# A change to a kernel

A Trainium2 kernel in Tile. Each change is traced through the code before it is run; then its result is given, and at the end why.

## The inputs

From the reference program:

~~~python
kernel_name = 'mk_conv_preact_d2_conv_nchw96_9f5660'
~~~

The reference program's inputs, by name, type and shape:

~~~text
x: float32 [4, 96, 128, 128]
L0_conv_in_w: float32 [192, 96]
L0_conv_in_b: float32 [192]
L0_conv_dw_w: float32 [192, 1, 3, 3]
L0_conv_dw_b: float32 [192]
L0_conv_x_proj_weight: float32 [4, 8, 192]
L0_conv_dt_projs_weight: float32 [4, 192, 6]
L0_conv_dt_projs_bias: float32 [4, 192]
L0_conv_A_logs: float32 [768, 1]
L0_conv_Ds: float32 [768]
L0_conv_ln_w: float32 [192]
L0_conv_ln_b: float32 [192]
L0_conv_out_w: float32 [96, 192]
L0_conv_out_b: float32 [96]
L1_conv_w_conv2: float32 [96, 96, 3, 3]
L1_conv_aw1: float32 [96, 96, 3, 3]
L1_conv_aw2: float32 [96, 96, 3, 3]
L1_conv_aw3: float32 [96, 96, 3, 3]
L1_conv_w_full: float32 [96, 192, 1, 1]
L1_conv_b_full: float32 [96]
L1_conv_sc1: float32 []
L1_conv_sc2: float32 []
L1_conv_res_coef: float32 []
L1_conv_nc1: float32 []
L1_conv_nc2: float32 []
~~~

## The kernel

This version passes the check below. Parts that the changes do not touch are left out, as marked.

~~~python
import math
from contextlib import ExitStack
import concourse.bass as bass
import concourse.tile as tile
from concourse import mybir
from concourse.masks import make_identity
from concourse._compat import with_exitstack
F32 = mybir.dt.float32
BF16 = mybir.dt.bfloat16
AF = mybir.ActivationFunctionType
ALU = mybir.AluOpType
AX = mybir.AxisListType
PSUM = bass.MemoryType.PSUM
DRAM = bass.MemoryType.DRAM
C = 96
H = W = 128
L = H * W
CH = 512
NCH = L // CH
R = CH // W
RANK = 6
NK = 4
GN_EPS = 1e-5
LN_EPS = 1e-5
TOTAL = float(C * L)
KK = 9
PW = W + 1
# ... lines 28 to 35 stand in the diff
GROUP = 9
NG = H // GROUP
NSTRIP = (H + AR - 1) // AR
# ... lines 39 to 46 left out
SN = 1024
NS = L // SN
RS = SN // W
UW = 16
NU = W // UW
ZR = 8
HS = 8
# ... lines 54 to 84 left out
):
    nc = tc.nc
    NB = x.shape[0]
    const = ctx.enter_context(tc.tile_pool(name="const", bufs=1))
    small = ctx.enter_context(tc.tile_pool(name="small", bufs=2))
    dram = ctx.enter_context(tc.tile_pool(name="dram", bufs=2, space=DRAM))
    def load(src, name):
        t = const.tile(list(src.shape), F32, name=name, tag=name)
        nc.sync.dma_start(t, src)
        return t
    def load_inner(src, name, pool=const):
        t = pool.tile([128, 2] + list(src.shape[2:]), F32, name=name, tag=name)
        for p, j, c0, c1, at in ((0, 0, 0, 96, 0), (96, 1, 0, 32, 0), (0, 1, 32, 96, 1), (64, 1, 32, 96, 1)):
# ... lines 98 to 100 left out
    with tc.tile_pool(name="wx", bufs=1) as wx:
# ... lines 102 to 108 left out
        for _, ch, g, p, n in HALVES:
# ... lines 110 to 127 left out
        at = 32 * q + 16
# ... lines 129 to 135 left out
    zeros = filled(0.0, "zeros", PW + 4)
# ... lines 137 to 152 left out
    def combine(ps, stats, mat, name, mv=None):
# ... lines 154 to 157 left out
        p1 = bank(ps)[:n, 0:2]
        nc.tensor.matmul(p1, lhsT=mat, rhs=mv, start=True, stop=True)
        r = small.tile([n, 2], F32, name=name, tag=name)
        nc.vector.tensor_copy(r, p1)
        d2 = small.tile([n, 1], F32, name=f"d2{n}", tag=f"d2{n}")
        nc.vector.tensor_sub(d2, mv[:, 0:1], r[:, 0:1])
        nc.vector.tensor_mul(d2, d2, d2)
        p2 = bank(ps)[:n, 0:2]
# ... lines 166 to 182 left out
    def other_weights():
        wdt = const.tile([128, 3, NK, 128], BF16, name="wdt", tag="wdt")
        wbc = const.tile([128, 3, 2, 128], BF16, name="wbc", tag="wbc")
        outws = const.tile([C, 2, C], F32, name="outws", tag="outws")
        outbs = const.tile([C, 1], F32, name="outbs", tag="outbs")
        with (
            tc.tile_pool(name="w0", bufs=1, side="right") as w0,
            tc.tile_pool(name="ps0", bufs=1, space=PSUM, side="right") as ps0,
# ... lines 191 to 234 left out
        return ps.tile([128, CH], F32, name="bank", tag="bank")
    def part(ps, *shape):
        n = 1
        for d in shape[1:]:
            n *= d
        t = bank(ps)[: shape[0], :n]
        return t if len(shape) == 2 else t.rearrange("p (a b) -> p a b", b=shape[2])
# ... lines 242 to 269 left out
        before = {}
# ... lines 271 to 285 left out
        for _ in gen:
            pass
    def project_weights(pool):
        ws = []
# ... lines 290 to 330 left out
        stats = pool.tile([C, NCH, 6], F32, name="stats", tag="stats")
# ... lines 332 to 346 left out
        ws, taps = weights
        SP = ZR * PW + 2
        last = H // ZR - 1
        with tc.tile_pool(name="a2", bufs=2, side="left") as p2:
# ... lines 351 to 403 left out
                def f():
                    nc.scalar.activation(to, v, AF.Tanh)
                    later(lambda: nc.vector.scalar_tensor_tensor(
                        to, to, 1.0, v, ALU.add, ALU.mult
                    ))
# ... lines 409 to 557 left out
        nc.scalar.activation(dst, src, AF.Softplus, bias=bias)
    def ssm_scan(zb, xrows, yms, ready):
# ... lines 560 to 562 left out
        ):
# ... lines 564 to 590 left out
                xr = p1.tile([128, 2 * SN], BF16, name="xr", bufs=4)
# ... lines 592 to 772 left out
                if n % 2 == 0:
                    rows_in(n + 6)
                yield 2.6
# ... lines 776 to 782 stand in the diff
            rd = dram.tile([L], F32, name="rd")
            ys, sums_of, near, made = {}, {}, {}, {}
            def load_y(c):
                if c < NS:
                    ys[c] = p2.tile([C, 2, SN], F32, name="y", bufs=3)
                    nc.sync.dma_start(ys[c], ym[:, :, bass.ts(c, SN)])
# ... lines 789 to 792 left out
            def sums(c, j):
                sq, pm = sums_of[c]
                for g in range(4):
                    rhs = sq if g % 2 else ys[c][:, j]
                    nc.tensor.matmul(
                        pm[32 * g : 32 * g + 32],
                        lhsT=mean192[:, 0:32],
                        rhs=rhs[:, bass.ts(g // 2, CH)],
                        start=(j == 0),
                        stop=(j == 1),
                    )
                if j == 0:
                    squares(c, 1)
# ... lines 806 to 811 left out
            def inverse(c):
                m, q = made[c][:, 0], made[c][:, 1]
                nc.vector.tensor_mul(m, m, m)
                nc.vector.tensor_sub(q, q, m)
                nc.vector.tensor_scalar(q, q, 0.0, None, ALU.max)
            def roots(c):
# ... lines 818 to 825 stand in the diff
                nc.sync.dma_start(xr, xb[:, bass.ts(c, SN)])
                near[c] = xr, to
            def spread_out(c):
                xr, to = near[c]
                r = p2.tile([C, SN], F32, name="r")
                nc.gpsimd.dma_start(r, to.partition_broadcast(C))
                near[c] = xr, r
# ... lines 833 to 847 stand in the diff
            yield 2.0
            for c in range(NS + 2):
                new, old = c < NS, c - 2 if c >= 2 else None
                mid = c - 1 if 1 <= c <= NS else None
                if old is not None:
                    po = projected(old, 0)
# ... lines 854 to 868 left out
                if mid is not None:
                    xr = near[mid][0]
                    nc.scalar.activation(xr, xr, AF.Identity, bias=outbs)
                    spread_out(mid)
                yield 1.4
                if old is not None:
                    scaled(old, 1, po)
                    load_y(c + 1)
                if new:
# ... lines 878 to 884 stand in the diff
                yield 1.4
    def split_norm(xnew, x1d, x2d, stats, keep, cnt, ps, side, planes, vector):
        with ExitStack() as pools:
            p4 = pools.enter_context(tc.tile_pool(name="n4", bufs=3, side=side))
# ... lines 889 to 924 left out
                r = p2.tile([C, SN], F32, name="xr")
# ... lines 926 to 995 left out
            def stored(i, m, h):
                if planes:
                    return planes_of(
                        later, p2, h, RS, lambda pl: store_planes(nc.sync, m, i * RS, RS, pl),
                        vector=vector(i, m is x2d),
# ... lines 1001 to 1027 stand in the diff
                        )
                        later(lambda o=o, x=x, f=f, op=op: nc.vector.scalar_tensor_tensor(
                            o, x, thr, f, op, ALU.mult
                        ))
                    later(stored(i, m, h), 1 + 3 * side_ * planes)
                for _ in range(6 if planes else 1):
# ... lines 1034 to 1048 stand in the diff
        c1, c2 = 1.0 / (2.0 * (1.0 - a2)), 1.0 / (2.0 * a2 * (a2 - 1.0))
        nc.vector.tensor_scalar(wt[:, :, 0], v[:, :, 0], 1.0 / a2, None, ALU.mult)
        nc.vector.tensor_copy(wt[:, :, 5], v[:, :, 2])
        for i, f, c, x in ((1, 1.0, c1, c1), (3, a2, c2, c2 * AA)):
            nc.vector.scalar_tensor_tensor(s, v[:, :, 2], f, v[:, :, 0], ALU.mult, ALU.add)
            nc.vector.tensor_scalar(s, s, c, None, ALU.mult)
# ... lines 1055 to 1058 left out
    def pair_weights():
        four, nine, taps = [], [], []
        with tc.tile_pool(name="wq", bufs=2, side="right") as pw:
# ... lines 1062 to 1085 left out
    def stacked_weights(pool, wd, name, eng=nc.sync):
# ... lines 1087 to 1090 left out
        eng.dma_start(w1[0:96], wd[:, 0])
        eng.dma_start(w1[96:128], wd[0:32, 1])
        eng.dma_start(w2[0:64], wd[32:96, 1])
        eng.dma_start(w2[64:128], wd[0:64, 2])
# ... lines 1095 to 1100 stand in the diff
        n = wd.shape[3]
        w1 = pool.tile([128, NP, n], F32, name=f"{name}1", tag=f"{name}1")
        w2 = pool.tile([128, NP, n], F32, name=f"{name}2", tag=f"{name}2")
        w3 = pool.tile([128, 2, n], F32, name=f"{name}3", tag=f"{name}3")
        eng.dma_start(w1[0:96], wd[:, 0])
        eng.dma_start(w1[96:128], wd[64:96, 1])
        for h in (1, 2):
            eng.dma_start(w2[64 * h - 64 : 64 * h], wd[0:64, h])
        for j, of in enumerate((FOUR, TWO)):
            for i, p in of:
                eng.dma_start(w3[p : p + 32, j], wd[64:96, 2, i])
        return w1, w2, w3
    def padded(t, r):
        v = t[:, : r * PP].rearrange("p (h w) -> p h w", w=PP)
        nc.gpsimd.memset(v[:, :, W + 1 : PP], 0.0)
# ... lines 1116 to 1155 stand in the diff
    def pairs_of(ps):
        return ps.tile([128, 2, CH], F32, name="two", tag="two")
    def products(ps, jobs, ws, later, evac, threes=False, fill=()):
# ... lines 1159 to 1191 stand in the diff
                        rhs=rhs,
                        start=False,
                        stop=True,
                    )
        outer, sums = evac
        fill = iter(fill)
# ... lines 1198 to 1202 left out
        to = {0: a[:, 0], 5: a[:, 1]}
        for i, _ in TWO:
# ... lines 1205 to 1213 left out
        to = {1: a[:, 0], 3: a[:, 1], 2: b[:, 0], 4: b[:, 1]}
        for i, _ in FOUR:
# ... lines 1216 to 1220 left out
        sums(a, b)
        later.tick()
        yield 0.4 + 0.6 * share
# ... lines 1224 to 1229 stand in the diff
        def copy_of(x, name, bufs):
            t = pool.tile([128, 2, AR * TN], F32, name=name, bufs=bufs)[:m, :, :n]
            nc.scalar.copy(t, x[:m, :, :n])
            return t
        def outer(c):
            later(lambda: got.append(copy_of(c, "ends", 2)))
        def sums(a, b):
            def first():
                t = copy_of(a, "odd", 1)
                later(lambda: combined(t))
            def combined(t):
                w = pool.tile([128, 2, AR * TN], F32, name="wide", bufs=1)[:m, :, :n]
                ends, v = got[0], b[:m, :, :n]
                nc.vector.tensor_sub(w[:, 1], t[:, 1], v[:, 1])
                nc.vector.tensor_add(w[:, 0], t[:, 1], v[:, 1])
                nc.vector.tensor_sub(v[:, 1], t[:, 0], v[:, 0])
                nc.vector.tensor_add(v[:, 0], t[:, 0], v[:, 0])
                for k, j, f in ((1, 1, AA), (2, 0, AA * AA), (0, 0, 1.0), (3, 1, AA**3)):
                    if k == 0:
                        nc.vector.tensor_add(v, ends, v)
                    for p, e, o in parts:
                        nc.vector.scalar_tensor_tensor(
                            at(o, k), rows(w[p:e, j]), f, rows(v[p:e, j]), ALU.mult, ALU.add
                        )
                later(then)
            later(first)
# ... lines 1256 to 1278 left out
        def part(self, *shape):
            return part(self.ps, *shape)
# ... lines 1281 to 1377 left out
        def part(self, m, n):
            return pairs_of(self.ps)[:m, 0, :n]
        def both(self, s, g, ks, kept):
            k0, k1 = ks
            n = (k1 - k0) * C
            pk = pairs_of(self.ps)[: 2 * NV + 1, :, :n]
            t = self.pool.tile([2 * NV + 1, 2, 5 * C], F32, name="kt", tag="kt", bufs=2)
            slots = min(AR, H - s * AR + 1) // 3
            for m in (0, 1):
                kept[m] = t[:, m].rearrange("p (t o) -> p t o", o=C)
                for k in range(k0, k1):
                    kh, kw = divmod(k, 3)
                    o = (s % 2 * AR + kh * slots + 2 * g) * PW + kw
                    nc.tensor.transpose(
                        pk[:, m, (k - k0) * C : (k - k0 + 1) * C],
                        self.flat(m)[0:C, o : o + 6 * NV + 1 : 3],
                        ident,
                    )
            self.later(lambda: nc.scalar.activation(
                t[:, :, :n], pk, AF.Copy, scale=patches[0 : 2 * NV + 1]
            ))
            self.later.tick()
            yield 0.3 * (k1 - k0)
# ... lines 1401 to 1411 left out
        r0, r = r
        def f():
            if m:
                for i in range(v.shape[1]):
                    nc.vector.bn_stats(img.c2a[96:128, k + i], v[96:128, i])
                to = img.c2d[64:96, r0 * W : (r0 + r) * W]
            else:
                to = img.vd[64:96, (r0 + 1) * PW : (r0 + 1 + r) * PW]
            to = to.rearrange("c (h w) -> c h w", h=r)
            for i in range(v.shape[1]):
                nc.sync.dma_start(to[:, 3 * i : 3 * i + v.shape[2]], v[96:128, i])
        return f
    def first_64(img, m, t, parts, chunks, k):
        def f():
            if m:
                for p, e, v, _ in parts:
                    for i in range(v.shape[1]):
                        nc.vector.bn_stats(img.c2b[p:e, k + i], v[:, i])
            for q, (r0, r) in enumerate(chunks):
                if m:
                    to = img.c2d[0:64, r0 * W : (r0 + r) * W]
                else:
                    to = img.vd[0:64, (r0 + 1) * PW : (r0 + 1 + r) * PW]
                nc.sync.dma_start(to, t[64 * q : 64 * q + 64, : to.shape[1]])
# ... lines 1436 to 1478 left out
    def attention(img, ps):
        with (
            tc.tile_pool(name="d1", bufs=1, side="left") as p1,
            tc.tile_pool(name="d2", bufs=2, side="left") as p2,
        ):
            later = Later()
            chunks = strips_of(AR // 2)
            chunks = [(c[0][0], sum(r for _, r in c)) for c in chunks]
            todo = [(2, c) for c in chunks]
            if not img.mapped:
# ... lines 1489 to 1544 stand in the diff
                    hr = r // 2
# ... lines 1546 to 1577 stand in the diff
                                    nc.vector.bn_stats(
                                        img.c2b[:, 2 * s + i], oc[:, i * per * W : (i + 1) * per * W]
                                    )
                                for q in range(2):
                                    at = (r0 + q * hr) * W
                                    nc.sync.dma_start(
                                        img.c2d[0:64, at : at + hr * W],
                                        oc[64 * q : 64 * q + 64, : hr * W],
                                    )
                        else:
                            to = [
                                (64 * q, 64 * q + 64, vv[0:64, q * hr : (q + 1) * hr])
                                for q in range(2)
# ... lines 1591 to 1598 stand in the diff
                yield from taps.weights()
                ws = product_stack(p1, taps.wt, "wa", nc.scalar)
            else:
                ws = product_stack(p1, img.watd, "wa", nc.scalar)
            yield 3.0
# ... lines 1604 to 1620 stand in the diff
        img.mapped = True
        with (
            tc.tile_pool(name="g1", bufs=1, side="left") as p1,
            tc.tile_pool(name="g2", bufs=2, side="left") as p2,
            tc.tile_pool(name="g3", bufs=3, side="left") as p3,
        ):
            later = Later()
            ws = [stacked_weights(p1, wd, f"wn{i}") for i, wd in enumerate(nine)]
            todo = [(m, c) for s in strips_of(3) for m in (0, 1) for c in s]
            maps = (img.x1d, img.x2d)
            raw = {}
            def load(c):
                if c in raw or c >= len(todo):
                    return
                m, (r0, r) = todo[c]
                n = r * PW + 1
                tiles = []
                for i, parts in enumerate(STACK):
                    y = p3.tile([128 if i < 2 else C, 3 * PW + 4], F32, name=f"y{i}")
                    for p, c0, c1, dh, d in parts:
                        at = (r0 + dh) * PW + d
                        nc.sync.dma_start(y[p : p + c1 - c0, :n], maps[m][c0:c1, at : at + n])
                    tiles.append(y)
                raw[c] = tiles
# ... lines 1645 to 1676 left out
            def lift(rows):
                for _ in range(4 if rows < H else H // LR):
                    a = lifted[0]
                    if img.lifts is None or a + LR > rows:
                        return
                    lifted[0] = a + LR
                    h = img.lifts.tile([C, LR * PP + 4], F32, name="lift")
                    to = padded(h, LR)
# ... lines 1685 to 1693 stand in the diff
            yield from lift(H)
            yield from taps.weights()
            nc.scalar.dma_start(img.watd, taps.wt)
    def attn_output(img, ps, side):
        keep = img.keep
        up, low, thr, scale, shift = (keep[n] for n in ("up", "low", "thr", "scale", "shift"))
        ob = out[img.b].rearrange("c h w -> c (h w)")
        with (
            tc.tile_pool(name="f1", bufs=1, side=side) as p1,
            tc.tile_pool(name="f3", bufs=2, side=side) as p3,
        ):
            so, _ = combine(ps, img.ost.rearrange("p c s -> p (c s)"), mean96, "so")
            ro = col("ro")
            rsqrt(ro, so[:, 1:2])
            n = NSTRIP
            mva, mvb = (p1.tile([128, 2], F32, name=f"mv_{i}") for i in "ab")
            for mv, st, p, e, k in (
                (mva, img.c2a, 96, 128, 4 * n - 1 if img.mapped else 3 * n),
                (mvb, img.c2b, 0, 64, 2 * n - (not img.mapped)),
                (mvb, img.c2b, 64, 128, 2 * n - 1),
            ):
                v = st[p:e, :k].rearrange("p c s -> p (c s)")
                nc.vector.bn_aggr(mv[p:e], v)
            halves = ((mva[96:128], m96[96:128]), (mvb, mrows[img.mapped]))
            def over(n):
                pt = bank(ps)[:, 0:n]
                for i, (mv, mat) in enumerate(halves):
# ... lines 1721 to 1749 left out
            for t in range(NS):
# ... lines 1751 to 1753 left out
                x1 = p3.tile([C, SN], F32, name="x1")
# ... lines 1755 to 1761 left out
                nc.vector.scalar_tensor_tensor(e, xx, thr, e, ALU.is_gt, ALU.mult)
                nc.vector.scalar_tensor_tensor(e, xx, low[:, 0:1], e, ALU.mult, ALU.add)
                for h in range(2):
                    sl = bass.ts(h, CH)
# ... lines 1766 to 1774 stand in the diff
            self.xnew = dram.tile([C, L], F32, name="xnew", bufs=3)
            self.x1p, self.x2p, self.vp = planes[b % 2]
            self.x1d, self.x2d, self.vd = maps if b == 0 else (None, None, None)
            self.stats = istats[b % 2].tile([C, NCH, 6], F32, name="xstats", tag="xstats")
# ... lines 1779 to 1782 left out
        def begin(self):
            self.c2d, self.od = (dram.tile([C, L], F32, name=n) for n in ("c2d", "od"))
            n = NSTRIP
            self.c2a, self.c2b, self.ost = (
                istats[self.b % 2].tile([p, k, 6], F32, name=m, tag=m)
# ... lines 1788 to 1794 stand in the diff
                self.xnew, *halves, self.stats, self.keep, self.cnt, ps, side, self.b > 0, vector
            )
        def attend(self, ps):
            yield from attention(self, ps)
        def close(self, ps, side):
            yield from attn_output(self, ps, side)
    npair = NB // 2
    zb, yms = (
        [dram.tile(shape, F32, name=f"{n}{p}", tag=f"{n}{p}", bufs=1) for p in range(npair)]
        for n, shape in (("zb", [2, 2 * C, NU, H, UW]), ("yms", [2, 2 * C, L]))
    )
    xrows = [
        dram.tile([2, 2, 3 * RANK + 6, L], BF16, name=f"xrows{b}", tag=f"xrows{b}", bufs=1)
# ... lines 1808 to 1823 left out
    last = ssm_scan(zb, xrows, yms, ready)
    with tc.tile_pool(name="wp", bufs=1, side="left") as wp:
        stats = {}
        stats[0], run = image_stats(0, wp)
        weights = project_weights(wp)
        with tc.tile_pool(name="a0", bufs=8, side="right") as p2:
            drain(run(p2, 8, nc.sync))
# ... lines 1831 to 1853 left out
    istats = [ctx.enter_context(tc.tile_pool(name="istats0", bufs=1, side="left"))]
    imgs = {0: Image(0)}
# ... lines 1856 to 1861 left out
    drain(last)
    in_order(first)
    istats.append(ctx.enter_context(tc.tile_pool(name="istats1", bufs=1, side="right")))
    psr = ctx.enter_context(tc.tile_pool(name="psr", bufs=2, space=PSUM, side="right"))
    imgs[1] = Image(1)
    lifting = ExitStack()
# ... lines 1868 to 1874 stand in the diff
    early.close()
    const = ctx.enter_context(tc.tile_pool(name="const2", bufs=1, side="left"))
    wful = load(w_full, "wful")
    m96 = filled(1.0 / C, "m96", 128, 128)
    mrows = []
    for i, rows in enumerate((H // 2, H // 2 + 1)):
        mrows.append(const.tile([128, 128], F32, name=f"mrows{i}", tag=f"mrows{i}"))
# ... lines 1882 to 1885 left out
    pairs = []
    for b in range(NB):
        after = []
        if b:
            imgs[b].begin()
# ... lines 1891 to 1897 stand in the diff
        if not pairs:
            next(left)
            pairs.extend(product_stack(wp, wd, f"wd{i}") for i, wd in enumerate(four))
# ... lines 1901 to 1904 left out
    drain(imgs[NB - 1].close(psr, "right"))
# ... lines 1906 to 1918 left out
    for at, k in ((0, 0), (8, 2), (32, 1), (40, 3)):
# ... lines 1920 to 1969 left out
~~~

## The check

Each version is built for the chip and then run in the instruction-level simulator with its race detector on. The run must end, and the outputs must be finite and agree with the reference within bounds. A version can fail by a data race, a semaphore race, a deadlock, NaN or inf, wrong values, a read of memory that it has not written, or a refusal by the build. The simulator fills memory that was never written with NaN and refuses most reads of bytes that still belong to an earlier tile. Tile gives a tile its slot at its first write; tiles of one tag take their slots in the order in which the code first writes them, while other ready work may be reordered; a deadlock over slots is found when the kernel is built. The race detector takes semaphore waits and drains, with what follows from them, as order. Queue order serves between TensorE's matmuls and transposes, except in the row-tile case below; on another engine it does not order a compute instruction's write after an earlier compute instruction's read, whatever the distance. It also counts as data races, when nothing orders them, two engines on one PSUM bank and 32-partition quadrant, reads included; two matmuls from different row tiles of one tiling mode into one bank and quadrant; and two Pool instructions in which different Q7 cores both read or both write the same 16 partitions, the cores being counted from each operand's start partition. A wait on an engine's compute instruction covers its earlier compute instructions. Most reads of SBUF or PSUM bytes last written under another tensor's name are refused, padding included.

## Change 1, to the kernel above

~~~diff
--- before.py
+++ after.py
@@ -28,8 +28,8 @@
 TW = 4
 NP = TW + 2
 TN = W // TW
-PT = TN + 1
-PP = PT * TW
+PB = TN + 1
+PP = PB * TW
 AA = 2.0
 AR = 12
 LR = 4
@@ -776,7 +776,7 @@
             store()
             into_y(total - 1)
             store()
-    def ssm_output(b, yms, xnew, stats, ps, side):
+    def ssm_output(b, yms, xnew, stats, ps, side, turned):
         with tc.tile_pool(name="c2", bufs=2, side=side) as p2:
             xb = x[b].rearrange("c h w -> c (h w)")
             ym = yms.rearrange("(j p) l -> p j l", j=2)
@@ -818,8 +818,15 @@
                 q = made[c][:, 1]
                 nc.scalar.activation(q, q, AF.Sqrt, bias=eps[0:RS])
             def back(c):
-                q = made.pop(c)[:, 1]
-                nc.vector.reciprocal(q, q)
+                m, q = (made[c][:, i] for i in range(2))
+                made.pop(c)
+                if turned:
+                    nc.vector.reciprocal(
+                        m.rearrange("p (j t) -> p t j", j=TW), q.rearrange("p (t j) -> p t j", j=TW)
+                    )
+                    q = m
+                else:
+                    nc.vector.reciprocal(q, q)
                 to = rd[bass.ts(c, SN)]
                 nc.gpsimd.dma_start(to.rearrange("(p f) -> p f", f=W), q)
                 xr = p2.tile([C, SN], F32, name="xr")
@@ -833,15 +840,23 @@
             def projected(c, h):
                 po = part(ps, C, CH)
                 for j in range(2):
+                    rhs, to = ys[c][:, j, bass.ts(h, CH)], po
+                    if turned:
+                        rhs = turned_view(rhs)
+                        to = po.rearrange("p (h j t) -> p h j t", t=TN, j=TW)
                     nc.tensor.matmul(
-                        po, lhsT=outws[:, j], rhs=ys[c][:, j, bass.ts(h, CH)],
-                        start=(j == 0), stop=(j == 1),
+                        to, lhsT=outws[:, j], rhs=rhs, start=(j == 0), stop=(j == 1)
                     )
                 return po
             def scaled(c, h, po):
                 xr, r = (t[:, bass.ts(h, CH)] for t in near[c])
                 nc.vector.tensor_mul(r, po, r)
-                nc.gpsimd.tensor_add(xr, r, xr)
+                if turned:
+                    v = r.rearrange("p (h j t) -> p h j t", t=TN, j=TW)
+                    nc.gpsimd.tensor_add(v, v, turned_view(xr))
+                    xr = r
+                else:
+                    nc.gpsimd.tensor_add(xr, r, xr)
                 nc.vector.bn_stats(stats[:, 2 * c + h], xr)
             for c in range(3):
                 load_y(c)
@@ -878,7 +893,7 @@
                     sums(c, 1)
                 yield 1.4
                 if old is not None:
-                    nc.sync.dma_start(xnew[:, bass.ts(old, SN)], near.pop(old)[0])
+                    nc.sync.dma_start(xnew[:, bass.ts(old, SN)], near.pop(old)[turned])
                 yield 1.4
                 if new:
                     rows(c)
@@ -1001,27 +1016,30 @@
                     )
                 at = (i * RS + 1) * PW
                 return lambda: nc.scalar.dma_start(m[:, at : at + RS * PW], h)
-            half = [dict(name=f"half{j}") for j in range(2)]
-            if planes:
-                half = [dict(name="half")] * 2
+            half = [p2.tile([C, RS * PP], F32, name=f"half{j}", bufs=1) for j in range(2)] if planes else []
+            for h in half:
+                nc.gpsimd.memset(h.rearrange("p (a b) -> p a b", b=PB)[:, :, TN:PB], 0.0)
             for i in range(NS):
                 y = ahead.pop(0)
                 piece(i + 3)
-                v = y.rearrange("p (h w) -> p h w", w=W)
                 for side_, m in ((0, x1d), (1, x2d)):
-                    n = RS * PP + 4 if planes else RS * PW
-                    h = p2.tile([C, n], F32, **half[side_])
+                    op = ALU.is_le if side_ else ALU.is_gt
                     if planes:
-                        to = padded(h, RS)
+                        h = half[side_]
+                        v, to = (
+                            t.rearrange("p (a b) -> p a b", b=b)[:, :, 0:TN]
+                            for t, b in ((y, TN), (h, PB))
+                        )
+                        k, parts = TW * R, 2
                     else:
+                        h = p2.tile([C, RS * PW], F32, name=f"half{side_}")
                         hv = h.rearrange("p (h w) -> p h w", w=PW)
                         nc.gpsimd.memset(hv[:, :, 0:1], 0.0)
-                        to = hv[:, :, 1:PW]
-                    op = ALU.is_le if side_ else ALU.is_gt
-                    for a in range(0, RS, R) if planes else (0,):
-                        r = R if planes else RS
-                        x, o = v[:, a : a + r], to[:, a : a + r]
-                        f = part(ps, C, R, W) if planes else o
+                        v, to = y.rearrange("p (h w) -> p h w", w=W), hv[:, :, 1:PW]
+                        k, parts = RS, 1
+                    for a in range(0, k * parts, k):
+                        x, o = v[:, a : a + k], to[:, a : a + k]
+                        f = part(ps, C, k, TN) if planes else o
                         nc.scalar.activation(
                             f, x, AF.Identity,
                             scale=scale[:, side_ : side_ + 1], bias=shift[:, side_ : side_ + 1],
@@ -1034,15 +1052,17 @@
                     later.tick()
                     yield 2.5 if planes else 3.5
             later.flush()
+    def turned_view(v):
+        return v.rearrange("p (h t j) -> p h j t", t=TN, j=TW)
     def new_map(name):
         m = dram.tile([C, (H + 2) * PW + 4], F32, name=name, tag=name, bufs=1)
         nc.sync.dma_start(m[:, 0:PW], zeros[:, 0:PW])
         nc.sync.dma_start(m[:, (H + 1) * PW :], zeros[:, 0 : PW + 4])
         return m
     def new_planes(name):
-        m = dram.tile([C, NP, H + 3, PT], F32, name=name, tag=name, bufs=1)
+        m = dram.tile([C, NP, H + 3, TN], F32, name=name, tag=name, bufs=1)
         for h in (0, H + 1, H + 2):
-            nc.sync.dma_start(m[:, :, h], zeros[:, 0:PT].unsqueeze(1).to_broadcast([C, NP, PT]))
+            nc.sync.dma_start(m[:, :, h], zeros[:, 0:TN].unsqueeze(1).to_broadcast([C, NP, TN]))
         return m
     def products_weights(wt, v, s):
         a2 = AA * AA
@@ -1095,6 +1115,9 @@
         for i in range(k):
             eng.dma_start(w3[32 * i : 32 * i + 32], wd[64:96, 2, i])
         return w1, w2, w3
+    PAIRS = ((0, 5), (1, 3), (2, 4))
+    PAIR = {i: k for k, pair in enumerate(PAIRS) for i in pair}
+    SLOT = {i: pair.index(i) for pair in PAIRS for i in pair}
     FOUR = ((1, 0), (3, 32), (2, 64), (4, 96))
     TWO = ((0, 64), (5, 96))
     def product_stack(pool, wd, name, eng=nc.sync):
@@ -1116,40 +1139,81 @@
         nc.gpsimd.memset(v[:, :, 0:1], 0.0)
         nc.gpsimd.memset(t[:, r * PP :], 0.0)
         return v[:, :, 1 : W + 1]
-    def planes_of(later, pool, t, r, then, most=RS, vector=False, bufs=2):
-        a2, n = AA * AA, r * PT
-        def by_k(t, k, n=2):
-            return t[:, k : k + r * PP].rearrange("p (t k) -> p k t", k=TW)[:, 0:n]
-        def tile(name, k, bufs=None):
-            return pool.tile([C, k, most * PT], F32, name=name, bufs=bufs)[:, :, :n]
+    def planes_of(later, pool, t, r, then, most=RS, vector=False, bufs=2, p=C):
+        a2 = AA * AA
+        v = t[:, : r * PP].rearrange("p (h x) -> p h x", x=PP)
+        def made():
+            f = pool.tile([p, most, 6 * TN + 4], F32, name="diff", bufs=1)[:, :r]
+            pl = pool.tile([p, NP, most * TN], F32, name="pl", bufs=bufs)[:, :, : r * TN]
+            at, out = 0, []
+            for n in (2 * PB, 2 * TN, 2 * PB):
+                out.append(f[:, :, at : at + n])
+                at += n
+            return out, pl
+        def sums(eng, mid, outer, pl):
+            f1, f2 = mid[:, :, 0:TN], mid[:, :, PB : PB + TN]
+            f3, f0 = outer[:, :, 0:TN], outer[:, :, TN:]
+            for i, op, x, y in (
+                (1, eng.tensor_add, f2, f1), (2, eng.tensor_sub, f2, f1),
+                (0, eng.tensor_sub, f2, f0), (5, eng.tensor_sub, f3, f1),
+            ):
+                op(pl[:, i].rearrange("p (h t) -> p h t", t=TN), x, y)
         def at_once():
-            df, eo, pl = tile("df", TW, 1), tile("eo", 2, 1), tile("pl", NP, bufs)
+            (mid, outer, df), pl = made()
             stt = nc.vector.scalar_tensor_tensor
-            nc.vector.tensor_sub(df, by_k(t, 2, TW), by_k(t, 0, TW))
-            stt(eo, by_k(t, 1), -a2, by_k(t, 3), ALU.mult, ALU.add)
-            nc.vector.tensor_add(pl[:, 1], eo[:, 1], eo[:, 0])
-            nc.vector.tensor_sub(pl[:, 2], eo[:, 1], eo[:, 0])
-            stt(pl[:, 0:NP:5], df[:, 0:2], -a2, df[:, 2:4], ALU.mult, ALU.add)
+            stt(mid, v[:, :, : 2 * PB], -a2, v[:, :, 2 * PB :], ALU.mult, ALU.add)
+            stt(
+                outer, v[:, :, 2 * PB : 2 * PB + 2 * TN], -a2, v[:, :, 1 : 1 + 2 * TN],
+                ALU.mult, ALU.add,
+            )
+            nc.vector.tensor_sub(df, v[:, :, 2 * PB :], v[:, :, : 2 * PB])
             for i, f in ((3, AA), (4, -AA)):
-                stt(pl[:, i], df[:, 1], f, df[:, 2], ALU.mult, ALU.add)
+                stt(
+                    pl[:, i].rearrange("p (h t) -> p h t", t=TN),
+                    df[:, :, 0:TN], f, df[:, :, PB : PB + TN], ALU.mult, ALU.add,
+                )
+            sums(nc.vector, mid, outer, pl)
             later(lambda: then(pl))
         def scaled():
-            x4 = pool.tile([C, most * PP], F32, name="x4", bufs=bufs)[:, : r * PP]
-            x2 = tile("x2", 2, bufs)
+            x4 = pool.tile([p, most * PP], F32, name="x4", bufs=bufs)[:, : r * PP]
+            x2 = pool.tile([p, most, 2, PB], F32, name="x2", bufs=1)[:, :r]
             nc.scalar.mul(x4, t[:, : r * PP], a2)
-            nc.scalar.mul(x2, by_k(t, 1, TW)[:, 0:TW:2], AA)
-            later(lambda: differences(x4, x2))
+            nc.scalar.mul(x2, v.rearrange("p h (k b) -> p h k b", b=PB)[:, :, 0:TW:2], AA)
+            later(lambda: differences(x4.rearrange("p (h x) -> p h x", x=PP), x2))
         def differences(x4, x2):
-            f, pl = tile("df", TW, 1), tile("pl", NP, bufs)
-            nc.gpsimd.tensor_sub(f, by_k(t, 2, TW), by_k(x4, 0, TW))
-            nc.gpsimd.tensor_sub(x2[:, 0], x2[:, 1], x2[:, 0])
-            nc.gpsimd.tensor_sub(x2[:, 1], by_k(t, 4)[:, 0], by_k(t, 2)[:, 0])
-            for i, x in ((3, x2), (1, f[:, 1:3])):
-                nc.gpsimd.tensor_add(pl[:, i], x[:, 1], x[:, 0])
-                nc.gpsimd.tensor_sub(pl[:, i + 1], x[:, 1], x[:, 0])
-            nc.gpsimd.tensor_sub(pl[:, 0:NP:5], f[:, 2:4], f[:, 0:2])
+            (mid, outer, df), pl = made()
+            d1, d2 = df[:, :, 0:TN], df[:, :, PB : PB + TN]
+            sub, add = nc.gpsimd.tensor_sub, nc.gpsimd.tensor_add
+            sub(mid, v[:, :, 2 * PB :], x4[:, :, : 2 * PB])
+            sub(outer, v[:, :, 1 : 1 + 2 * TN], x4[:, :, 2 * PB : 2 * PB + 2 * TN])
+            sub(d2, v[:, :, 3 * PB : 3 * PB + TN], v[:, :, PB : PB + TN])
+            sub(d1, x2[:, :, 1, 0:TN], x2[:, :, 0, 0:TN])
+            for i, op in ((3, add), (4, sub)):
+                op(pl[:, i].rearrange("p (h t) -> p h t", t=TN), d2, d1)
+            sums(nc.gpsimd, mid, outer, pl)
             later(lambda: then(pl), 2)
         return at_once if vector else scaled
+    def pixel_planes(later, pool, t, r, then):
+        v = t[:, : r * PP].rearrange("p (h x) -> p h x", x=PP)
+        def x(k):
+            return v[:, :, k : k + W - TW + 1 : TW]
+        def made():
+            f = pool.tile([C, 6, r, TN], F32, name="diff", bufs=1)
+            pl = pool.tile([C, NP, r * TN], F32, name="pl")
+            stt = nc.vector.scalar_tensor_tensor
+            for k in range(TW):
+                stt(f[:, k], x(k), -AA * AA, x(k + 2), ALU.mult, ALU.add)
+            for k in (1, 2):
+                nc.vector.tensor_sub(f[:, 3 + k], x(k + 2), x(k))
+            to = [pl[:, i].rearrange("p (h t) -> p h t", t=TN) for i in range(NP)]
+            nc.vector.tensor_sub(to[0], f[:, 2], f[:, 0])
+            nc.vector.tensor_sub(to[5], f[:, 3], f[:, 1])
+            nc.vector.tensor_add(to[1], f[:, 2], f[:, 1])
+            nc.vector.tensor_sub(to[2], f[:, 2], f[:, 1])
+            for i, a in ((3, AA), (4, -AA)):
+                stt(to[i], f[:, 4], a, f[:, 5], ALU.mult, ALU.add)
+            later(lambda: then(pl))
+        return made
     def store_planes(eng, m, r0, r, pl):
         to = m[:, :, r0 + 1 : r0 + 1 + r].rearrange("c i h t -> c i (h t)")
         eng.dma_start(to, pl)
@@ -1159,33 +1223,32 @@
         w1, w2, w3 = ws
         share = sum(r * (e - p) for p, e, _, _, _, r in jobs) / (128.0 * AR)
         def tiles(v, o, r):
-            v = v[:, o * PT : (o + r) * PT]
+            v = v[:, o * TN : (o + r) * TN]
             if threes:
-                v = v.rearrange("p (i q t) -> p q i t", q=3, t=PT)
-                return v[:, :, :, 0:TN]
-            return v.rearrange("p (h t) -> p h t", t=PT)[:, :, 0:TN]
+                return v.rearrange("p (i q t) -> p q i t", q=3, t=TN)
+            return v
         def of(to, r):
             to = to[:, : r * TN]
             if threes:
                 return to.rearrange("p (q i t) -> p q i t", q=3, t=TN)
-            return to.rearrange("p (h t) -> p h t", t=TN)
+            return to
         def main(to, i):
             for k, w in enumerate((w1, w2)):
                 for p, e, c, t, o, r in jobs:
                     nc.tensor.matmul(
                         of(to[p:e], r),
                         lhsT=w[:, i, c : c + e - p],
-                        rhs=tiles(t[k][:, i], o, r),
+                        rhs=tiles(t[k][PAIR[i]][:, SLOT[i]], o, r),
                         start=(k == 0),
                         stop=False,
                     )
         def rest(j, group, to):
             for i, q in group:
-                for p, e, c, (ya, _, yc), o, r in jobs:
+                for p, e, c, (ya, _, (yc,)), o, r in jobs:
                     if q < 64:
                         rhs = tiles(yc[q : q + 32], o, r)
                     else:
-                        rhs = tiles(ya[q : q + 32, i], o + (2 if q == 64 else 1), r)
+                        rhs = tiles(ya[PAIR[i]][q : q + 32, SLOT[i]], o + (2 if q == 64 else 1), r)
                     nc.tensor.matmul(
                         of(to[i][p:e], r),
                         lhsT=w3[q : q + 32, j, c : c + e - p],
@@ -1224,6 +1287,8 @@
     def outputs(pool, m, n, parts, later, then):
         got = []
         def at(v, k):
+            if len(v.shape) == 4:
+                return v[:, :, k]
             return v.rearrange("p h (t k) -> p h t k", k=TW)[:, :, :, k]
         def rows(v):
             return v.rearrange("p (h t) -> p h t", t=TN)
@@ -1489,56 +1554,67 @@
                 todo = [(m, c) for c in chunks for m in (0, 1)] + todo
             maps = (img.x1p, img.x2p, img.vp)
             raw, cols = {}, {}
-            def load(c):
-                if c < len(todo):
-                    m, (r0, r) = todo[c]
-                    r = (r + 2) // 3 * 3
-                    ya = p2.tile([128, NP, (AR + 2) * PT], F32, name="ya")
-                    yc = p2.tile([64, AR * PT], F32, name="yc")
-                    for p, e, c0, h, k in ((0, 96, 0, 0, 2), (96, 128, 64, 1, 1)):
-                        to = ya[p:e, :, : (r + k) * PT]
-                        src = maps[m][c0 : c0 + e - p, :, r0 + h : r0 + h + r + k]
-                        nc.sync.dma_start(to, src.rearrange("c i h t -> c i (h t)"))
+            def load(c, k):
+                if c >= len(todo):
+                    return
+                m, (r0, r) = todo[c]
+                r = (r + 2) // 3 * 3
+                i0, i1 = PAIRS[k]
+                pair = slice(i0, i1 + 1, i1 - i0)
+                ya = p2.tile([128, 2, (AR + 2) * TN], F32, name="ya", bufs=8)
+                for p, e, c0, h, n in ((0, 96, 0, 0, 2), (96, 128, 64, 1, 1)):
+                    src = maps[m][c0 : c0 + e - p, pair, r0 + h : r0 + h + r + n]
+                    nc.sync.dma_start(
+                        ya[p:e, :, : (r + n) * TN], src.rearrange("c i h t -> c i (h t)")
+                    )
+                raw.setdefault(c, ([], []))[0].append(ya)
+                if k == 1:
+                    yc = p2.tile([64, AR * TN], F32, name="yc")
                     for i, p in FOUR[:2]:
                         src = maps[m][64:96, i, r0 + 2 : r0 + 2 + r]
                         nc.sync.dma_start(
-                            yc[p : p + 32, : r * PT], src.rearrange("c h t -> c (h t)")
+                            yc[p : p + 32, : r * TN], src.rearrange("c h t -> c (h t)")
                         )
-                    raw[c] = ya, yc
+                    raw[c][1].append(yc)
             def turn(c):
                 if c >= len(todo):
-                    return []
-                n = (todo[c][1][1] + 2) // 3 * 3 * PT
-                ya, yc = raw.pop(c)
-                yb = p2.tile([128, NP, AR * PT], F32, name="yb")
+                    return [None] * 6
+                n = (todo[c][1][1] + 2) // 3 * 3 * TN
+                yb = []
+                ya, yc = raw[c]
                 cols[c] = ya, yb, yc
-                def copy(h, i):
+                def copy(h, k):
+                    if h == 1:
+                        yb.append(p2.tile([128, 2, AR * TN], F32, name="yb", bufs=4))
                     nc.scalar.copy(
-                        yb[64 * h - 64 : 64 * h, i, :n], ya[0:64, i, h * PT : h * PT + n]
+                        yb[k][64 * h - 64 : 64 * h, :, :n], ya[k][0:64, :, h * TN : h * TN + n]
                     )
-                return [
-                    lambda h=h, i=i: copy(h, i)
-                    for i in (slice(0, NP, 5), slice(1, 4, 2), slice(2, 5, 2))
-                    for h in (1, 2)
-                ]
-            load(0)
-            load(1)
+                return [lambda h=h, k=k: copy(h, k) for k in range(3) for h in (1, 2)]
+            def both(*fs):
+                return lambda: [f() for f in fs if f]
+            def loading(c, k):
+                return lambda: load(c, k)
+            for c in (0, 1):
+                for k in range(3):
+                    load(c, k)
             for f in turn(0):
                 f()
             c = 0
-            own = p1.tile([C, AR * PP + 4], F32, name="own")
+            own = p1.tile([128, AR * PP], F32, name="own")
             if not img.mapped:
                 taps = PairTaps(ps, later, p1)
-                vt = own
-                vv = padded(vt, AR)
+                nc.gpsimd.memset(own, 0.0)
+                last = own[64:96, : AR * W]
+                vv = own.rearrange("p (h j b) -> p h j b", j=TW, b=PB)[:, :, :, 0:TN]
                 def value_out(r0, r):
                     def f():
                         hr = r // 2
                         for i, a in enumerate((0, hr)):
+                            def then(pl, a=a):
+                                store_planes(nc.sync, img.vp[0:64], r0 + a, hr, pl[0:64])
+                                store_planes(nc.sync, img.vp[64:96], r0 + a, hr, pl[96:128])
                             later(planes_of(
-                                later, p2, vt[:, a * PP :], hr,
-                                lambda pl, a=a: store_planes(nc.sync, img.vp, r0 + a, hr, pl),
-                                AR // 2, bufs=1,
+                                later, p2, own[:, a * PP :], hr, then, AR // 2, bufs=1, p=128
                             ), 3 * i)
                     return f
                 for s, (r0, r) in enumerate(chunks):
@@ -1546,32 +1622,39 @@
                     for m in (0, 1):
                         fill = turn(c + 1)
                         t = cols.pop(c)
+                        raw.pop(c)
                         r3 = (r + 2) // 3 * 3
                         to = taps.rings[m][:, s % 2, :r3]
                         def first_out(m=m, r0=r0, r=r, r3=r3, to=to):
-                            v = to[96:128, :, 0:W].rearrange("p (q i) w -> p q i w", q=3)
-                            if not m:
-                                nc.scalar.copy(
-                                    vv[64:96, :r3].rearrange("p (i q) w -> p q i w", q=3), v
+                            v = to[96:128, :, 0:W].rearrange("p (q i) (t j) -> p q i j t", q=3, j=TW)
+                            if m:
+                                x = to[96:128, :, 0:W]
+                                for q in range(0, r, 4):
+                                    k = min(4, r - q)
+                                    nc.vector.bn_stats(img.c2a[96:128, 3 * (r0 // AR) + q // 4], x[:, q : q + k])
+                                d = last.rearrange("p (h j t) -> p h j t", j=TW, t=TN)
+                            else:
+                                d = vv[96:128]
+                            for q in range(3):
+                                nc.gpsimd.tensor_copy(d[:, q:r3:3], v[:, q])
+                            if m:
+                                nc.sync.dma_start(
+                                    img.c2d[64:96, r0 * W : (r0 + r) * W], last[:, : r * W]
                                 )
-                                return
-                            od = img.c2d[64:96].rearrange("c (h w) -> c h w", w=W)
-                            for q in range(3):
-                                x = v[:, q, : (r - q + 2) // 3]
-                                nc.vector.bn_stats(img.c2a[96:128, 3 * (r0 // AR) + q], x)
-                                nc.sync.dma_start(od[:, r0 + q : r0 + r : 3], x)
                         evac = outputs(
                             p2, 128, r3 * TN, [(0, 128, to[:, :, 0:W])], later, first_out
                         )
                         yield from products(
                             ps, [(0, 128, 0, t, 0, r3)], pairs[m], later, evac, True,
-                            [None, None] + fill[:4],
+                            [
+                                both(fill[0], loading(c + 2, 0)), fill[1], None, loading(c + 2, 1)
+                            ],
                         )
                         yield from taps.some(1 if m else 2)
                         jobs = [(64 * q, 64 * q + 64, 128, t, q * hr, hr) for q in range(2)]
                         if m:
                             oc = p2.tile([128, AR // 2 * W], F32, name="oc", bufs=1)
-                            to = [(0, 128, oc[:, : hr * W].rearrange("p (h w) -> p h w", w=W))]
+                            to = [(0, 128, oc[:, : hr * W].rearrange("p (h j t) -> p h j t", j=TW, t=TN))]
                             def then(oc=oc, s=s, r0=r0, hr=hr):
                                 per = 3 if hr % 4 else 4
                                 for i in range(hr // per):
@@ -1591,8 +1674,9 @@
                             ]
                             then = value_out(r0, r)
                         evac = outputs(p2, 128, hr * TN, to, later, then)
-                        yield from products(ps, jobs, pairs[m], later, evac, fill=fill[4:])
-                        load(c + 2)
+                        yield from products(ps, jobs, pairs[m], later, evac, fill=[
+                            None, None, both(fill[2], loading(c + 2, 2)), *fill[3:]
+                        ])
                         c += 1
                         yield from taps.some(1 if m else 2)
                     taps.complete(s, min(r, 3 * NV - r0))
@@ -1604,17 +1688,25 @@
             for i, (r0, r) in enumerate(chunks):
                 fill = turn(c + 1)
                 t = cols.pop(c)
-                oc = own[:, : AR * W]
+                raw.pop(c)
+                oc = own[0:C, : AR * W]
                 def out(oc=oc, r0=r0, r=r):
                     for a in range(0, r, 4):
                         nc.vector.bn_stats(
                             img.ost[:, (r0 + a) // 4], oc[:, a * W : (a + 4) * W]
                         )
                     nc.sync.dma_start(img.od[:, r0 * W : (r0 + r) * W], oc[:, : r * W])
-                to = [(0, C, oc[:, : r * W].rearrange("p (h w) -> p h w", w=W))]
+                v = oc[:, : r * W]
+                if img.mapped:
+                    v = v.rearrange("p (h w) -> p h w", w=W)
+                else:
+                    v = v.rearrange("p (h j t) -> p h j t", j=TW, t=TN)
+                to = [(0, C, v)]
                 evac = outputs(p2, C, r * TN, to, later, out)
-                yield from products(ps, [(0, C, 0, t, 0, r)], ws, later, evac, fill=fill)
-                load(c + 2)
+                yield from products(ps, [(0, C, 0, t, 0, r)], ws, later, evac, fill=[
+                    both(fill[0], loading(c + 2, 0)), fill[1], both(fill[2], loading(c + 2, 1)),
+                    fill[3], both(fill[4], loading(c + 2, 2)), fill[5],
+                ])
                 c += 1
             later.flush()
     def direct_maps(img, ps):
@@ -1685,9 +1777,8 @@
                     src = img.vd[:, (a + 1) * PW : (a + LR + 1) * PW]
                     src = src.rearrange("c (h w) -> c h w", w=PW)
                     nc.sync.dma_start(to, src[:, :, 1:PW])
-                    later(planes_of(
-                        later, img.lifts, h, LR, lambda pl, a=a: store_planes(nc.sync, img.vp, a, LR, pl),
-                        LR, True,
+                    later(pixel_planes(
+                        later, img.lifts, h, LR, lambda pl, a=a: store_planes(nc.sync, img.vp, a, LR, pl)
                     ), 2)
                     yield 1.2
             yield from pair_sets(img, taps, later, p2, 3, inputs, convolve, lift)
@@ -1766,9 +1857,19 @@
                     pf = part(ps, C, CH)
                     nc.tensor.matmul(pf, lhsT=w1, rhs=o[:, sl], start=True, stop=False)
                     nc.tensor.matmul(pf, lhsT=w2, rhs=c2[:, sl], start=False, stop=True)
-                    nc.vector.scalar_tensor_tensor(e[:, sl], pf, lb, e[:, sl], ALU.add, ALU.add)
+                    if img.mapped:
+                        nc.vector.scalar_tensor_tensor(x1[:, sl], pf, lb, e[:, sl], ALU.add, ALU.add)
+                    else:
+                        for a in range(0, CH, W):
+                            px, pe, po = (
+                                v[:, a : a + W].rearrange("p (j t) -> p j t", j=TW)
+                                if i < 2
+                                else v[:, a : a + W].rearrange("p (t j) -> p j t", j=TW)
+                                for i, v in enumerate((pf, e[:, sl], x1[:, sl]))
+                            )
+                            nc.vector.scalar_tensor_tensor(po, px, lb, pe, ALU.add, ALU.add)
                     yield 2.6
-                nc.sync.dma_start(ob[:, bass.ts(t, SN)], e)
+                nc.sync.dma_start(ob[:, bass.ts(t, SN)], x1)
     class Image:
         def __init__(self, b):
             self.b = b
@@ -1788,7 +1889,7 @@
                 for m, p, k in (("c2a", 128, 4 * n), ("c2b", 128, 2 * n), ("ost", C, H // 4))
             )
         def norm(self, yms, ps, side):
-            yield from ssm_output(self.b, yms, self.xnew, self.stats, ps, side)
+            yield from ssm_output(self.b, yms, self.xnew, self.stats, ps, side, self.b > 0)
         def split(self, ps, side, vector=lambda i, second: False):
             halves = (self.x1p, self.x2p) if self.b else (self.x1d, self.x2d)
             yield from split_norm(
@@ -1868,7 +1969,7 @@
     imgs[0].lifts = lifting.enter_context(tc.tile_pool(name="lifts", bufs=2, side="right"))
     light = chain(
         imgs[1].norm(yms[0][1], psr, "right"),
-        imgs[1].split(psr, "right", lambda i, second: second or i % 2 > 0),
+        imgs[1].split(psr, "right", lambda i, second: second),
     )
     co_run(left, light, 1.0)
     drain(left)
@@ -1891,7 +1992,7 @@
             if b + 1 < NB:
                 imgs[b + 1] = Image(b + 1)
                 after.append(imgs[b + 1].norm(yms[(b + 1) // 2][(b + 1) % 2], psr, "right"))
-                after.append(imgs[b + 1].split(psr, "right"))
+                after.append(imgs[b + 1].split(psr, "right", lambda i, second: second))
             after.append(imgs[b - 1].close(psr, "right"))
         light = chain(*([] if b else [light]), *after)
         left = imgs[b].attend(psl)
~~~

### Trace

1. Hunks in order.
- `PT` becomes `PB` = 33, `PP` = 132.
- `ssm_output` gains `turned`: `back`, `projected`, `scaled` and the `xnew` store use (h, j, t) order.
- `split_norm`: two persistent `half{j}` tiles, bufs=1, one pad memset.
- `new_planes`: 32 wide.
- `PAIRS`, `PAIR`, `SLOT`; `planes_of` rewritten (tags diff, pl, x4, x2); new `pixel_planes`.
- `products`: `t[k][PAIR[i]][:, SLOT[i]]`; `at` takes 4-D views.
- `attention`: `ya` bufs=8, `yb` bufs=4 per pair, loads moved into `fill`; `own` on 128 partitions; `last = own[64:96]`; `first_out` uses GpSimd copies and new `bn_stats`.
- `lift` uses `pixel_planes`; `attn_output` writes `x1`; `vector` lambdas.

2. Is the turned order consistent in `ssm_output`? `reciprocal` writes m[j*32+t] = 1/q[t*4+j]. `turned_view(rhs)` is (h, j, t) into a contiguous `po`, 512 fp32, one bank. `r` is broadcast from turned `rd`. `tensor_add(v, v, turned_view(xr))` has both operands at partition 0 in SBUF. `near.pop(old)[turned]` picks index 1, `r`. All agree.

3. Padding in `planes_of`. A row is four blocks of 33, block j holding pixels 4t+j, with a zero at index 32. With x(k) = pixel 4t+k-1: `mid` gives p2-4p0 = f1 and p3-4p1 = f2. `outer` reads `v[1:65]` = p0[1..31], pad, p1[0..30], p1[31]... Index 1+32 = 33 is p1[0], so the halves are p0[t+1] (pad at t=31) and p1[t]. The other operand `v[66:130]`: p2[0..31], then index 98 (pad), then p3[0..30]. So f3 = p0[t+1]-4p2[t] = x5-4x3 and f0 = p1[t]-4p3[t-1] = x2-4x0. Correct. `df`: p2-p0 = x3-x1 and p3-p1 = x4-x2, matching the old planes 3 and 4. `diff` needs 66+64+66 = 196 = 6*32+4. The pads come from `memset(...[:, :, TN:PB])` and `memset(own, 0.0)`; later writes touch only `0:TN` of each block.

4. `split_norm` loop: k = 16, parts = 2, `y` has 1024/32 = 32 blocks; `part(ps, C, 16, 32)` is 512 columns. The `half` tile is rewritten each trip, so trip i's `planes_of` reads must be traced before trip i+1's write. `stored` is queued with delay 1 or 4 and there are 6 ticks per trip; the GpSimd path chains one more `later`. For the second map `vector` is now always true, so `at_once` runs at about tick 5. For the first, `scaled` and `differences` come by about tick 3. The `Later` class is left out; the printed delays fit.

5. Slots of `ya` (8). Six are taken by c = 0, 1. In trip 0: (2,0) takes the seventh, (2,1) the eighth, and (2,2) is the ninth, so it needs ya(0,0) released. It is issued at the third fill of the second `products`, after pair (0,5) is used there. `yb` (4): trip 0 holds three, yb(1,0) is the fourth, yb(1,1) at `fill[2]` needs yb(0,0), also finished by the third fill. `yc` (2): yc(2) is written at the fourth fill of the first `products`; yc(0) is read only where `q < 64`, the FOUR group, and the `threes` call and second call both read it. Is that a cycle? The second call of trip 0 still reads yc(0) in `rest`, while the yc(2) DMA waits on SP for that slot. That call needs no later SP DMA: its inputs were loaded earlier, and stores behind the blocked DMA release `pl`, `oc`, `own` only for evacuation work. Tile may reorder other ready work, so no cycle is shown. The fill positions (lines 1198 to 1220) are left out.

6. Chunks. `strips_of` is left out. Chunk rows sum to 128 with AR = 12: ten of 12 and one of 8, or with `c2b` count `2n-1` = 21: hr = 6 gives 2 groups per chunk (20), hr = 4 gives 1. That matches 21, so the last r = 8, r3 = 9.

7. `c2a` count. `attn_output` aggregates `3 * n` = 33 entries for an unmapped image. The old loop wrote three per chunk, q = 0..2, 33 in all. The new loop is `for q in range(0, r, 4)` writing `3 * (r0 // AR) + q // 4`. First chunk: entries 0, 1, 2. Chunk 5: 15, 16, 17. Last chunk, r0 = 120, r = 8: q = 0, 4 gives entries 30, 31. Entry 32 is not written by that loop.

8. Does the consumer change? The line `(mva, img.c2a, 96, 128, 4 * n - 1 if img.mapped else 3 * n)` is printed in the kernel and no hunk alters it: the `attn_output` hunk starts at line 1766. So `bn_aggr(mv[p:e], v)` reads `c2a[96:128, :33]`, entry 32 included. Could r be 9 for the last chunk? Loads use `r0 + h + r + n` up to H+3 = 131 rows: 120+9+2 = 131 with r rounded from 8, and the old `(r - q + 2) // 3` gives 3, 3, 2 rows, which exists for r = 8. `out` uses `range(0, r, 4)` into `ost` of 32 entries, again r = 8. Even r = 9 would need rows beyond H. `begin()` makes a fresh `c2a` tile for each image b > 0, so entry 32 is unwritten under that tile: uninitialised for image 1 or image 0's slot contents for later ones.

9. A second fault in the same loop: `to` holds rows in (q, i) order, row 3i+q at position 3q+i for r3 = 9. Positions 0..7 include rows 0,3,6,1,4,7,2,5 and position 8 is row 8, the excess row. So positions 0..7 are exactly the valid rows; this suspicion closes, and the values are right.

10. Operand legality in `first_out`. `bn_stats` input `x[:, q:q+4]` is 4 rows of 128 with pitch PW, 512 elements into one 6-value entry; the old form passed a 3-D view of up to 4 rows likewise, shape [32, 4, 128], which the printed code supports. The GpSimd copy has four free dims reduced to three after `[:, q]`: out [32, i, 4, 32], in the same. For m = 1 it writes partitions 64:96 from 96:128. `last.rearrange` has 12 rows, `q:r3:3` gives r3/3 rows. Whether GpSimd may shift partitions this way, the Trainium skill does not say; the race rule counts cores from each start partition, and Tile places waits for dependent Pool instructions. Consecutive copies q = 0..2 use the same cores for the same partitions, but `planes_of(p=128)` Pool reads of `own` and a copy writing `vv[96:128]` count cores differently: core 6 versus core 0. One reads and one writes `own` there, with overlap ordered by Tile; both reading partitions 96:112 (ring tile versus `own`) with different cores is a possible race if unordered. It cannot be settled from the printed lines.

11. `own[64:96]` now holds c2 data while `planes_of` reads all 128 partitions; `then` stores only `pl[0:64]` and `pl[96:128]`, and the bytes are initialised and finite. The `to` list for channels 0..63 uses `vv[0:64]`. In `attn_output` `x1` receives the result after `e` is formed; its earlier use is left out.

12. Weighing. The read of `c2a` entry 32 occurs on every schedule for any unmapped image, in `close` of image 1. A Pool race (step 10) or build refusal would come earlier but is only possible. Uninitialised bytes could show as NaN, but the check lists a read of unwritten memory as its own failure, and that is the expected first report.

Verdict before the run: it reads memory that it has not written, or goes out of bounds (chance of passing: 7 in 100).

### Result

The version read memory that it had not written, or went out of bounds.

~~~text
RuntimeError: Attempt to read data for sbuf tensor c2a_25465 (id: 2827) accessed memory that's potentially conflicting with
  - dA_21346 (line 650, id: 2197)
~~~

## Trying a fix

Steps 7 and 8 found it: `bn_aggr` reads 33 entries of `c2a`, and entry 32 is unwritten, so the read of `c2a_25465` (id 2827) meets bytes of `dA_21346` (id 2197). The unmapped count must become `3 * n - 1`; the 32 written entries already hold every row.

~~~diff
--- before.py
+++ after.py
@@ -1800,5 +1800,5 @@
             mva, mvb = (p1.tile([128, 2], F32, name=f"mv_{i}") for i in "ab")
             for mv, st, p, e, k in (
-                (mva, img.c2a, 96, 128, 4 * n - 1 if img.mapped else 3 * n),
+                (mva, img.c2a, 96, 128, 4 * n - 1 if img.mapped else 3 * n - 1),
                 (mvb, img.c2b, 0, 64, 2 * n - (not img.mapped)),
                 (mvb, img.c2b, 64, 128, 2 * n - 1),
~~~

With `n` = 11 the unmapped read ends at entry 31. Ten chunks write three entries of four rows and the last writes two, so the 32 entries cover 128 rows equally, and the mapped count stays 43. The patch adds no instruction or space. What remains is a fault hidden by the stop: wrong values in `attn_output`, or the Pool race left open in step 10, where copies start at partition 96 and other operands at 0. A pass is more likely than not. Chance of passing: 77 in 100.

The patched version passed the check.

The run confirms that reading one entry fewer closes the fault and that no second fault stood behind it in the check; the patched version was not run on a chip. The patch cures: `bn_aggr` now reads what `first_out` wrote, with no order added and no part of the change given up. That the last chunk has 8 rows rests on the left-out `strips_of`. The other place to mend is the `bn_stats` loop, which could be made to fill 33 entries again.

## Why change 1 failed

The check's rule decides: most reads of bytes that still belong to an earlier tile are refused, and this read by `bn_aggr` is one of them. In the passing kernel `for q in range(3)` wrote `3 * (r0 // AR) + q` in each of 11 chunks, entries 0 to 32, and so protected the read of 33. A chip would be harmed, by the code alone: six leftover fp32 words per partition would enter the statistics in `mva` (not run).

The trace in hindsight. Steps 7 and 8 decided it. Step 3's "later writes touch only `0:TN` of each block" is false for `last`, `own[64:96]`, which the copies for m = 1 fill densely, pads included; that is harmless, because `then` stores only `pl[0:64]` and `pl[96:128]`, as step 11 says. It is false too for `oc = own[0:C, : AR * W]` in the last loop of `attention`, which is also filled densely; that is harmless as well, because that loop makes no planes from `own`. Step 8's last clause is off in two places: the bytes were left over from an earlier tile, as the message's second name shows, and `istats[b % 2]` gives image 0's slot only to later images of even b. Steps 4, 5 and 6 rested on left-out lines (`Later`, fill positions, `strips_of`). The patched version keeps the GpSimd copies and the slot counts, so the doubts of steps 4, 5 and 10 raise nothing in the check; the partition-shifting copy on a chip is not run.

To carry over. When a change regroups the `bn_stats` writes into a statistics tile, recount the entries written on the short last chunk and compare them with the count that `bn_aggr` reads, even where that line is outside the diff.
